# A change to a kernel

A Trainium2 kernel in raw Bass. Each change is traced through the code before it is run; then its result is given, and at the end why.

## The inputs

From the reference program:

~~~python
kernel_name = 'mk_decoder_preln_d1_seqx_r8_7954e2'
~~~

The reference program's inputs, by name, type and shape:

~~~text
x: float32 [32, 64, 128]
ctx_1024: float32 [32, 64, 128]
mask_Bx1xS2_bk0: bool [32, 1, 64]
L0_attn_wq: float32 [8, 128, 64]
L0_attn_wk: float32 [8, 128, 64]
L0_attn_wv: float32 [8, 128, 64]
L0_attn_wo: float32 [8, 64, 128]
L0_attn_w_lr: float32 [128, 2]
L0_attn_w_target: float32 [128, 128]
L0_attn_w_gates: float32 [128, 8]
L0_attn_rms_w: float32 [128]
L0_xattn_W_out: float32 [128, 128]
L0_xattn_scale: float32 []
L0_xattn_log_C: float32 []
L0_ffn_ln_gamma: float32 [128]
L0_ffn_ln_beta: float32 [128]
L0_ffn_router_w: float32 [8, 128]
L0_ffn_gate_up_w: float32 [8, 512, 128]
L0_ffn_down_w: float32 [8, 128, 256]
~~~

## The kernel

This version passes the check below. Parts that the changes do not touch are left out, as marked.

~~~python
from contextlib import ExitStack
import concourse.bass as bass
import numpy as np
from concourse import mybir
ALU = mybir.AluOpType
ACT = mybir.ActivationFunctionType
F32 = mybir.dt.float32
BF16 = mybir.dt.bfloat16
I32 = mybir.dt.int32
U8 = mybir.dt.uint8
AX_X = mybir.AxisListType.X
P = 128
BATCH, S, D = 32, 64, 128
TOK = BATCH * S
NT = TOK // P
H, DH = 8, 64
NJ = H // 2
XH, XD = 16, 8
HH = XH // 2
XC = XD + 1
E, F = 8, 256
TOPK = 2
ROW = 132
CAP = TOK + P
JOBS = TOPK * TOK // P + E - 1
SPARE = JOBS - TOPK * TOK // P
PARTS = 4
PART = NT // PARTS
SLOTS = E * CAP + SPARE * P
NOWHERE = 1 << 20
LN_EPS = 1e-5
RMS_EPS = float(np.finfo(np.float32).eps)
ROUTER_EPS = 1e-8
CLAMP = 10000.0
FAR = -1e30
C_ID = 0
C_HEAD = C_ID + P
C_BASE = C_HEAD + 8
C_REV = C_BASE + E
C_LANE = C_REV + E
C_EDGE = C_LANE + 1
C_TRI = C_EDGE + NT
C_HALF = C_TRI + E * E
C_SIDE = C_HALF + 2
C_ALL = C_SIDE + 2
def constants():
    c = np.zeros((P, C_ALL), np.float32)
    c[:, C_ID:C_ID + P] = np.eye(P)
    c[:, C_HEAD:C_HEAD + 8] = (np.arange(P)[:, None] % 64 // XD) == np.arange(8)
    c[:, C_BASE:C_BASE + E] = np.arange(E) * CAP
    c[:, C_REV:C_REV + E] = E - np.arange(E)
    c[:, C_LANE] = np.arange(P)
    c[:, C_EDGE:C_EDGE + NT] = np.arange(NT) * P
    c[:, C_TRI:C_TRI + E * E] = np.tril(np.ones((E, E))).ravel()
    c[:, C_HALF:C_SIDE] = -0.5
    c[:, C_SIDE:] = (np.arange(P)[:, None] // S) == np.arange(2)
    b = np.zeros((P, 3 * P + S), np.float32)
    b[:, 0:P] = np.eye(P)
    b[:, P:2 * P] = np.triu(np.ones((P, P)), 1)
    b[:, 2 * P:3 * P] = 1.0
    b[:, 3 * P:] = np.where(np.arange(S) > np.arange(P)[:, None] % S, FAR, 0.0)
    row = np.zeros((P, NT, TOPK), np.int32)
    row[:] = np.arange(P)[:, None, None] + P * np.arange(NT)[:, None] + TOK * np.arange(TOPK)
    tail = np.zeros((P, ROW), np.float32)
    tail[:, 130] = np.full(P, NOWHERE, np.int32).view(np.float32)
    return c, b, row, tail
def decoder_layer(nc, x, ctx, ctxT, mask, wq, wk, wv, wo, small, woutT, guT, downT, consts,
                  bconsts, rows, tail, out):
    slots = nc.dram_tensor("slots", (SLOTS, ROW), F32, kind="Internal").ap()
    results = nc.dram_tensor("results", (TOPK * TOK, D), F32, kind="Internal").ap()
    with ExitStack() as stack:
        def sb(name, shape, dt=F32):
            return stack.enter_context(nc.sbuf_tensor(name, shape, dt))
        def sem(name):
            return stack.enter_context(nc.semaphore(name))
        cst = sb("cst", [P, C_ALL])
        bcst_f = sb("bcst_f", [P, 3 * P + S])
        bcst = sb("bcst", [P, 3 * P + S], BF16)
        wq_sb = sb("wq_sb", [P, H * DH])
        wk_sb = sb("wk_sb", [P, H * DH])
        wv_sb = sb("wv_sb", [P, H * DH])
        wo_sb = sb("wo_sb", [P, NJ, D])
        small_sb = sb("small_sb", [P, H + E + 5])
        wgate_sb = small_sb[:, 0:H]
# ... lines 85 to 95 left out
        side_ok = sb("side_ok", [P, NT, 2])
        ident = cst[:, C_ID:C_ID + P]
        half = cst[:, C_HALF:C_HALF + 2]
        rev = cst[:, C_REV:C_REV + E]
        ident_b = bcst[:, 0:P]
        before_b = bcst[:, P:2 * P]
        ones_b = bcst[:, 2 * P:3 * P]
        causal_b = bcst[:, 3 * P:3 * P + S]
        warm = sb("warm", [P, 512], BF16)
        x_all = sb("x_all", [P, NT, D])
        res_all = sb("res_all", [P, NT, D])
        def two(name, shape, dt=F32):
            t = sb(name, [shape[0], 2] + shape[1:], dt)
            return [t[:, 0], t[:, 1]]
        ctx_sb = two("ctx_sb", [P, D])
        ctxT_sb = two("ctxT_sb", [P, P])
        stat = sb("stat", [P, 6])
        mv_a = two("mv_a", [P, 2])
        var_a = two("var_a", [P, 1])
        rstd_a = two("rstd_a", [P, 1])
        t_sb = two("t_sb", [P, D])
        tT_sb = two("tT_sb", [P, P])
        qT_sb = two("qT_sb", [P, NJ, P])
        kbd = two("kbd", [P, NJ, 2, 2, S])
        v_sb = two("v_sb", [P, 2, NJ, DH])
        egate = two("egate", [P, H])
        rowmax = two("rowmax", [P, H])
        probs = two("probs", [P, H, S])
        den = two("den", [P, H])
        fac = two("fac", [P, H])
        pT_sb = sb("pT_sb", [P, NJ, P])
        oT_sb = sb("oT_sb", [P, NJ, P])
        x1_sb = two("x1_sb", [P, D])
        stat1 = sb("stat1", [P, 6])
        mv1 = two("mv1", [P, 2])
        var1 = two("var1", [P, 1])
        rstd1 = two("rstd1", [P, 1])
        xq_sb = two("xq_sb", [P, D])
        qbd = sb("qbd", [P, 8, P])
        vcb = two("vcb", [P, XH, 2, XC])
        etanh = sb("etanh", [P, XH * S])
        ex_sb = two("ex_sb", [P, XH, S])
        rden = sb("rden", [P, HH, 2])
        a_sb = two("a_sb", [P, 2, HH, XD])
        aT_sb = two("aT_sb", [64, 2, 2, S])
        x2_sb = two("x2_sb", [P, D])
        stat2 = sb("stat2", [P, 6])
        mv2 = two("mv2", [P, 2])
        var2 = two("var2", [P, 2])
        rstd2 = two("rstd2", [P, 2])
        xn_sb = two("xn_sb", [P, D])
        xhat = two("xhat", [P, D])
        pay = sb("pay", [P, 2, TOPK, ROW])
        xnT_sb = two("xnT_sb", [P, P])
        logit = sb("logit", [P, 2, E])
        nmax = sb("nmax", [P, 2])
        elog = sb("elog", [P, 2, E])
        esum = sb("esum", [P, 2])
        esum1 = sb("esum1", [P, 2])
        einv = sb("einv", [P, 2])
        pr0 = sb("pr0", [P, 2, E])
        pr1 = sb("pr1", [P, 2, E])
        pr2 = sb("pr2", [P, 2, E])
        top = sb("top", [P, 2, TOPK])
        largest = sb("largest", [P, TOPK, 2, E])
        first = sb("first", [P, TOPK, 2, E])
        pick = sb("pick", [P, TOPK, 2])
        onehot = sb("onehot", [P, 2, TOPK, E])
        both_b = sb("both_b", [P, 2, E], BF16)
        total_b = sb("total_b", [P, 2, E], BF16)
        place = sb("place", [P, 2, E])
        scratch = sb("scratch", [P, 2, TOPK, E])
        slot_f = sb("slot_f", [P, 2, TOPK])
        slot_i = sb("slot_i", [P, 2 * TOPK], I32)
        bank = [stack.enter_context(nc.psum_tensor(f"bank{n}", [P, 512], F32)) for n in range(6)]
        wide = stack.enter_context(nc.psum_tensor("wide", [P, 1024], F32))
        qk_ps = bank[0][:, :].rearrange("p (j t) -> p j t", j=NJ)
        k_ps = bank[1][:, :].rearrange("p (j b k) -> p j b k", j=NJ, b=2)
        v_ps = bank[2][:, :].rearrange("p (b j e) -> p b j e", b=2, j=NJ)
        s_ps = bank[3][:, :].rearrange("p (h k) -> p h k", h=H)
        oT_ps = bank[1][:, :].rearrange("p (j t) -> p j t", j=NJ)
        tr_ps = bank[4][:, 0:2 * P]
        gate_ps = bank[4][:, 2 * P:2 * P + H]
        b5 = bank[5]
        logit_ps = b5[:, 384:384 + E]
        rank_ps = b5[:, 256:256 + 2 * E].rearrange("p (t e) -> p t e", t=2)
        ca_ps = b5[:, 0:HH * 2 * XC].rearrange("p (h b c) -> p h b c", h=HH, b=2)
        l_x0, l_x = sem("l_x0"), sem("l_x")
        warm_ready = sem("warm_ready")
        l_c, l_b, l_small = sem("l_c"), sem("l_b"), sem("l_small")
        l_qk, l_v, l_mask, l_out = sem("l_qk"), sem("l_v"), sem("l_mask"), sem("l_out")
        l_rows, l_gu, l_down, l_tail = sem("l_rows"), sem("l_gu"), sem("l_down"), sem("l_tail")
        l_ctx = [sem("l_ctx0"), sem("l_ctx1")]
        l_ctxT = [sem("l_ctxT0"), sem("l_ctxT1")]
        kbd_zeroed, zeroed, bcst_ready, xscale_ready, valid_ready = (
            sem("kbd_zeroed"), sem("zeroed"), sem("bcst_ready"),
            sem("xscale_ready"), sem("valid_ready"))
        a_stat, a_mean, a_var, a_rstd, t_ready = (
            sem("a_stat"), sem("a_mean"), sem("a_var"), sem("a_rstd"), sem("t_ready"))
        t_turned, tT_ready = sem("t_turned"), sem("tT_ready")
        q_done, k_done, v_done, gate_done = sem("q_done"), sem("k_done"), sem("v_done"), sem("gate_done")
        qT_ready, k0_ready, k1_ready, v_ready = (
            sem("qT_ready"), sem("k0_ready"), sem("k1_ready"), sem("v_ready"))
        egate_ready, s_done, max_ready, shifted, probs_ready = (
            sem("egate_ready"), sem("s_done"), sem("max_ready"), sem("shifted"), sem("probs_ready"))
        den_ready, fac_sum, fac_ready, weighed = (
            sem("den_ready"), sem("fac_sum"), sem("fac_ready"), sem("weighed"))
        p_turned, pT_ready, o_done, oT_ready, wo_done = (
            sem("p_turned"), sem("pT_ready"), sem("o_done"), sem("oT_ready"), sem("wo_done"))
        x1_ready, x1_stat, x1_mean, x1_var, x1_rstd, xq_ready = (
            sem("x1_ready"), sem("x1_stat"), sem("x1_mean"), sem("x1_var"), sem("x1_rstd"),
            sem("xq_ready"))
        xq_turned, qbd_ready, xs_done, tanh_ready, ex_ready, vcb_ready = (
            sem("xq_turned"), sem("qbd_ready"), sem("xs_done"), sem("tanh_ready"), sem("ex_ready"),
            sem("vcb_ready"))
        ca_done, rden_ready, a_ready, a_turned, aT_ready, x2_done = (
            sem("ca_done"), sem("rden_ready"), sem("a_ready"), sem("a_turned"), sem("aT_ready"),
            sem("x2_done"))
        x2_ready, x2_stat, x2_mean, x2_var, x2_rstd = (
            sem("x2_ready"), sem("x2_stat"), sem("x2_mean"), sem("x2_var"), sem("x2_rstd"))
        res_ready, xhat_ready, xn_ready, xn_turned, xnT_ready, logit_done = (
            sem("res_ready"), sem("xhat_ready"), sem("xn_ready"), sem("xn_turned"),
            sem("xnT_ready"), sem("logit_done"))
        logit_ready, nmax_ready, elog_ready = sem("logit_ready"), sem("nmax_ready"), sem("elog_ready")
        picked = [sem(f"picked{n}") for n in range(PICK_STEPS)]
        both_ready, rank_done, place_ready, at_place, slot_sum, slot_ready = (
            sem("both_ready"), sem("rank_done"), sem("place_ready"), sem("at_place"),
            sem("slot_sum"), sem("slot_ready"))
        pay_ready = sem("pay_ready")
        scattered = sem("scattered")
        total_ready = sem("total_ready")
        tail_row_ready = sem("tail_row_ready")
        count_done, table_step, table_done, table_ready = (
            sem("count_done"), sem("table_step"), sem("table_done"), sem("table_ready"))
        tails_done = sem("tails_done")
        l_job = [sem(f"l_job{k}") for k in range(RING)]
        g_turned, gT_ready, gu_done, jtanh_ready, gated, hid_ready, meta_ready = (
            sem("g_turned"), sem("gT_ready"), sem("gu_done"), sem("jtanh_ready"), sem("gated"),
            sem("hid_ready"), sem("meta_ready"))
        h_turned, hT_ready, y_done, y_ready = (
            sem("h_turned"), sem("hT_ready"), sem("y_done"), sem("y_ready"))
        y_out = [sem(f"y_out{k}") for k in range(RING)]
        l_y = [sem(f"l_y{k}") for k in range(PARTS)]
        sum_step, stored = sem("sum_step"), sem("stored")
        g_sb = [sb(f"g_sb{k}", [P, ROW]) for k in range(RING)]
        gT_sb = [sb(f"gT_sb{k}", [P, P]) for k in range(3)]
        jtanh = [sb(f"jtanh{k}", [P, F]) for k in range(3)]
        hid = [sb(f"hid{k}", [P, F]) for k in range(3)]
# ... lines 244 to 247 left out
        hT_ps = [bank[3], bank[4]]
        gT_ps = wide[:, 0:P]
        y_ps = [bank[5][:, 0:D], wide[:, 512:512 + D]]
        counts = sb("counts", [P, E])
        over = sb("over", [P, E, NT])
        tiles = sb("tiles", [P, E])
# ... lines 254 to 262 left out
        def after(eng, semaphore, tile):
            if isinstance(tile, int) and tile < 0:
                return
            eng.wait_ge(semaphore, tile + 1)
        def settle(eng):
            eng.nop(nofuse=True)
        def tiles_loop(eng, step):
            for i in range(-1, 5):
                step(i, i % 2)
            with eng.Fori(2, NT // 2 - 1) as n:
                step(n * 2 + 1, 1)
                step(n * 2 + 2, 0)
            for i in range(NT - 1, NT + 4):
                step(i, i % 2)
        def has(i, lag):
            return not isinstance(i, int) or 0 <= i - lag < NT
        def at(t3, i):
            return t3[:, bass.ds(i, 1), :].rearrange("p a b -> p (a b)")
        def last(t):
            return min(t, NT - 1) if isinstance(t, int) else t
        def fill_tails(eng, kind, part):
            eng.wait_ge(tail_row_ready, 1)
            for e in range(part * E // 2, (part + 1) * E // 2):
                r = nc.values_load(
                    tail_row[0:1, e:e + 1], engines=[kind], min_val=0, max_val=SLOTS - P,
                    skip_runtime_bounds_check_because="e * CAP + a count of at most TOK")
                eng.dma_start(slots[bass.ds(r, P), :], tail_sb[:, :]).then_inc(tails_done, 16)
        def load_results(eng, choice):
            for k in range(RING):
                eng.wait_ge(y_out[k], 16 * len(range(k, JOBS, RING)))
            y_v = results.rearrange("(c t p) d -> p c t d", p=P, c=TOPK)
            for n in range(PARTS):
                eng.dma_start(y_all[:, choice, n * PART:(n + 1) * PART, :],
                              y_v[:, choice, n * PART:(n + 1) * PART, :]).then_inc(l_y[n], 16)
        block = stack.enter_context(nc.Block())
        @block.sync
        def _(sp):
# ... lines 300 to 305 left out
            def load_ctx(t, p):
                after(sp, vcb_ready, t - 2)
                settle(sp)
                sp.dma_start(ctx_sb[p], ctx[bass.ds(t * P, P), :]).then_inc(l_ctx[p], 16)
                after(sp, xs_done, t - 2)
                settle(sp)
                sp.dma_start(ctxT_sb[p], ctxT[:, bass.ds(t * P, P)]).then_inc(l_ctxT[p], 16)
            load_ctx(0, 0)
            sp.dma_start(x_all[:, 2:NT, :], x_v[:, 2:NT, :]).then_inc(l_x, 16)
# ... lines 315 to 329 left out
            def load_job(j, k):
                after(sp, meta_ready, j - RING)
                after(sp, jtanh_ready, j - RING)
                after(sp, g_turned, j - RING)
                settle(sp)
                r = nc.values_load(
                    table[0:1, bass.ds(j, 1)], engines=[mybir.EngineType.SP], min_val=0,
                    max_val=SLOTS - P,
                    skip_runtime_bounds_check_because="a job of an expert starts within its "
                    "region, and of the others there are at most SPARE")
                sp.dma_start(g_sb[k][:, :], slots[bass.ds(r, P), :]).then_inc(l_job[k], 16)
# ... lines 341 to 355 left out
        def _(pe):
            def mm(o, l, r, start=True, stop=True, **kw):
                return pe.matmul(o, lhsT=l, rhs=r, start=start, stop=stop, **kw)
            def turn_t(t, p):
                after(pe, t_ready, t)
                after(pe, egate_ready, t - 1)
                pe.transpose(tr_ps[:, 0:P], t_sb[p], ident).then_inc(t_turned, 1)
            def project_q(t, p):
                after(pe, tT_ready, t)
                for j in range(NJ):
                    ins = mm(qk_ps[:, j, :], wq_sb[:, j * P:(j + 1) * P], tT_sb[p])
                ins.then_inc(q_done, 1)
            def project_k(t, p):
                for j in range(NJ):
                    ins = mm(bank[1][:, j * P:(j + 1) * P], wk_sb[:, j * P:(j + 1) * P], tT_sb[p])
                ins.then_inc(k_done, 1)
            def project_v(t, p):
                for b in range(2):
                    for r in range(2):
                        ins = mm(bank[2][r * 64:(r + 1) * 64, b * 256:(b + 1) * 256],
                                 tT_sb[p][:, b * S:(b + 1) * S], wv_sb[:, r * 256:(r + 1) * 256])
                ins.then_inc(v_done, 1)
            def gates(t, p):
                after(pe, aT_ready, t - 3)
                mm(gate_ps, tT_sb[p], wgate_sb[:, :]).then_inc(gate_done, 1)
            def scores(t, p):
                after(pe, k0_ready, t)
                after(pe, k1_ready, t)
                for j in range(NJ):
                    for b in range(2):
                        mm(bank[3][b * S:(b + 1) * S, j * P:(j + 1) * P],
                           qT_sb[p][:, j, b * S:(b + 1) * S],
                           kbd[p][:, j, b].rearrange("p a k -> p (a k)"), start=(j == 0),
                           stop=False, skip_group_check=True)
                mm(s_ps, ident_b, causal_b.unsqueeze(1).broadcast_to([P, H, S]), start=False,
                   skip_group_check=True).then_inc(s_done, 1)
            def turn_p(t, p):
                after(pe, weighed, t)
                after(pe, qT_ready, last(t + 1))
                pr = probs[p].rearrange("p h k -> p (h k)")
                for j in range(NJ):
                    ins = pe.transpose(qk_ps[:, j, :], pr[:, j * P:(j + 1) * P], ident)
                ins.then_inc(p_turned, 1)
            def attend(t, p):
                after(pe, pT_ready, t)
                settle(pe)
                for j in range(NJ):
                    for b in range(2):
                        for r in range(2):
                            rows = slice(r * 64, r * 64 + 64)
                            ins = mm(oT_ps[rows, j, b * S:(b + 1) * S], v_sb[p][rows, b, j, :],
                                     pT_sb[rows, j, b * S:(b + 1) * S])
                ins.then_inc(o_done, 1)
            def project_o(t, p):
                after(pe, oT_ready, t)
                after(pe, shifted, last(t + 1))
                for j in range(NJ):
                    ins = mm(bank[3][:, 0:D], oT_sb[:, j, :], wo_sb[:, j, :],
                             start=(j == 0), stop=(j == NJ - 1))
                ins.then_inc(wo_done, 1)
            def turn_xq(t, p):
                after(pe, xq_ready, t)
                after(pe, logit_ready, t - 2)
                pe.transpose(b5[:, 0:P], xq_sb[p], ident).then_inc(xq_turned, 1)
            def cross_scores(t, p):
                after(pe, qbd_ready, t)
                if isinstance(t, int):
                    pe.wait_ge(l_ctxT[p], 16 * (t // 2) + 16)
                else:
                    pe.wait_ge(l_ctxT[p], (t - p) * 8 + 16)
                settle(pe)
                for f in range(2):
                    for b in range(2):
                        ins = mm(wide[b * S:(b + 1) * S, f * 512:(f + 1) * 512],
                                 ctxT_sb[p][f * 64:(f + 1) * 64, b * S:(b + 1) * S],
                                 qbd[f * 64:(f + 1) * 64, :, b * S:(b + 1) * S])
                ins.then_inc(xs_done, 1)
            def cross_attend(t, p):
                after(pe, x2_ready, t - 1)
                after(pe, ex_ready, t)
                after(pe, vcb_ready, t)
                for h in range(XH):
                    ins = mm(b5[(h % 2) * 64:(h % 2) * 64 + 64,
                                (h // 2) * 2 * XC:(h // 2 + 1) * 2 * XC],
                             ex_sb[p][:, h, :], vcb[p][:, h].rearrange("p b c -> p (b c)"))
                ins.then_inc(ca_done, 1)
            def turn_a(t, p):
                after(pe, a_ready, t)
                if isinstance(t, int) and t == 0:
                    after(pe, tT_ready, t + 3)
                after(pe, xnT_ready, t - 1)
                settle(pe)
                for b in range(2):
                    ins = pe.transpose(tr_ps[0:64, b * P:(b + 1) * P],
                                       a_sb[p][:, b].rearrange("p h d -> p (h d)"), ident)
                ins.then_inc(a_turned, 1)
            def cross_project(t, p):
                after(pe, aT_ready, t)
                if not has(t + 1, 0):
                    after(pe, logit_ready, t - 1)
                settle(pe)
                for b in range(2):
                    for r in range(2):
                        ins = mm(b5[b * S:(b + 1) * S, 0:D], aT_sb[p][:, b, r, :],
                                 woutT_sb[:, r, :], start=(r == 0), stop=(r == 1))
                ins.then_inc(x2_done, 1)
            def turn_xn(t, p):
                after(pe, xn_ready, t)
                if has(t + 4, 0):
                    after(pe, tT_ready, t + 4)
                elif has(t + 3, 0):
                    after(pe, egate_ready, t + 3)
                else:
                    after(pe, aT_ready, t)
                pe.transpose(tr_ps[:, 0:P], xn_sb[p], ident).then_inc(xn_turned, 1)
            def route(t, p):
                after(pe, xnT_ready, t)
                if p == 0:
                    after(pe, place_ready, t - 1)
                mm(logit_ps, xnT_sb[p], routerT_sb[:, :]).then_inc(logit_done, 1)
            def rank(t):
                after(pe, both_ready, t)
                for n in range(2):
                    mm(rank_ps[:, n], before_b, both_b[:, n], stop=False)
                    if n == 1:
                        mm(rank_ps[:, n], ones_b, both_b[:, 0], start=False, stop=False)
                    mm(rank_ps[:, n], ones_b, total_b[:, 0], start=False, stop=False)
                    ins = mm(rank_ps[:, n], ones_b, total_b[:, 1], start=False)
                ins.then_inc(rank_done, 2)
            def keep_warm(n, dst):
                for _ in range(n):
                    mm(dst, warm[:, 0:P], warm[:, :])
            free_bank = wide[:, 512:1024]
            pe.wait_ge(warm_ready, 1)
            keep_warm(9, free_bank)
            def step(i, p):
                q = 1 - p
                drain = isinstance(i, int) and NT <= i < NT + 2
                if isinstance(i, int) and i < 0:
                    pe.wait_ge(l_c, 16)
                if isinstance(i, int) and i == 0:
                    keep_warm(8, free_bank)
                    pe.wait_ge(l_qk, 32)
                    pe.wait_ge(l_v, 16)
                    pe.wait_ge(l_small, 16)
                    pe.wait_ge(bcst_ready, 1)
                if isinstance(i, int) and i == 1:
                    pe.wait_ge(zeroed, 3)
                    pe.wait_ge(l_out, 32)
                if has(i, 0):
                    project_q(i, p)
                if has(i, 4):
                    route(i - 4, p)
                if has(i, 0):
                    project_k(i, p)
                    gates(i, p)
                if has(i, 1):
                    turn_p(i - 1, q)
                if drain:
                    keep_warm(4 if i == NT else 7, bank[2][:, :])
                if has(i, 2):
                    turn_xq(i - 2, p)
                if has(i, 0):
                    scores(i, p)
                if isinstance(i, int) and 0 <= i < 2:
                    keep_warm(5, free_bank)
                if drain:
                    keep_warm(3 if i == NT else 6, bank[2][:, :])
                if has(i, 2):
                    cross_scores(i - 2, p)
                if has(i, 3):
                    cross_project(i - 3, q)
                if has(i, 1):
                    attend(i - 1, q)
                if has(i, 0):
                    project_v(i, p)
                if has(i, -1):
                    turn_t(i + 1, q)
                if drain:
                    keep_warm(3 if i == NT else 9, bank[2][:, :])
                if has(i, 2):
                    cross_attend(i - 2, p)
                if has(i, 3):
                    turn_xn(i - 3, q)
                if has(i, 1):
                    project_o(i - 1, q)
                if has(i, 2):
                    turn_a(i - 2, p)
                if p == 1 and has(i, 4):
                    rank(i - 4)
            tiles_loop(pe, step)
            pe.wait_ge(total_ready, NT)
            pe.wait_ge(place_ready, NT)
            mm(rank_ps[:, 0], ones_b, total_b[:, 0], stop=False)
            mm(rank_ps[:, 0], ones_b, total_b[:, 1], start=False).then_inc(count_done, 1)
            pe.wait_ge(table_step, TABLE_STEPS)
            for c in range(2):
                ins = mm(bank[3][0:1, c * P:(c + 1) * P], jval[:, c:c + 1], ident)
            ins.then_inc(table_done, 1)
            pe.wait_ge(table_ready, 1)
            keep_warm(12, bank[2][:, :])
            pe.wait_ge(l_gu, 16)
            pe.wait_ge(l_down, 16)
            def turn_g(j, k, lot):
                after(pe, gT_ready, j - 1)
                pe.wait_ge(l_job[k], lot * 16 + 16)
                pe.transpose(gT_ps, g_sb[k][:, 0:D], ident).then_inc(g_turned, 1)
            def gate_up(j, k, e):
                if not job(j, -1):
                    after(pe, gT_ready, j)
                mm(gu_ps[k % 3][:, :], gT_sb[k % 3][:, :], at(guT_sb, e)).then_inc(gu_done, 1)
            def turn_h(j, k):
                after(pe, hid_ready, j)
                for f in range(2):
                    ins = pe.transpose(hT_ps[k % 2][:, f * P:(f + 1) * P],
                                       hid[k % 3][:, f * P:(f + 1) * P], ident)
                ins.then_inc(h_turned, 1)
            def down(j, k, e):
                after(pe, hT_ready, j)
                if not job(j, -1):
                    after(pe, y_ready, j - 2)
                for f in range(2):
                    ins = mm(y_ps[k % 2], hT_sb[k % 3][:, f, :],
                             downT_sb[:, bass.ds(e, 1), f, :].rearrange("p a d -> p (a d)"),
                             start=(f == 0), stop=(f == 1))
                ins.then_inc(y_done, 1)
            def expert(j):
                return nc.values_load(
                    table[0:1, bass.ds(j + P, 1)], engines=[mybir.EngineType.PE], min_val=0,
                    max_val=E - 1,
                    skip_runtime_bounds_check_because="made on the chip as min(sum of flags, E - 1)")
# ... lines 587 to 602 left out
        def _(act):
            for dst, src, done in ((cst, consts, l_c), (wk_sb, wk, l_qk),
                                   (wo_sb, wo, l_out), (woutT_sb, woutT, l_out),
                                   (mask_sb, mask, l_mask), (rows_sb, rows, l_rows)):
                act.dma_start(dst[:], src).then_inc(done, 16)
            def copy(o, i):
                return nc.scalar.activation(o, i, ACT.Copy)
            def turn_t(t, p):
                after(act, t_turned, t)
                nc.scalar.activation(tT_sb[p], tr_ps[:, 0:P], ACT.Copy,
                                     scale=vecs[:, 0:1]).then_inc(tT_ready, 1)
            def evacuate(t, p):
                after(act, q_done, t)
                copy(qT_sb[p], qk_ps).then_inc(qT_ready, 1)
                after(act, k_done, t)
                copy(kbd[p][64:128, :, :, 1], k_ps[64:128]).then_inc(k1_ready, 1)
            def gates(t, p):
                after(act, gate_done, t)
                nc.scalar.activation(egate[p], gate_ps, ACT.Exp, scale=-1.0).then_inc(egate_ready, 1)
            def evacuate_v(t, p):
                after(act, v_done, t)
                copy(v_sb[p], v_ps).then_inc(v_ready, 1)
            def softmax(t, p):
                after(act, shifted, t)
                nc.scalar.activation(probs[p], probs[p], ACT.Exp,
                                     scale=float(DH ** -0.5)).then_inc(probs_ready, 1)
            def turn_p(t):
                after(act, p_turned, t)
                copy(pT_sb[:, :, :], qk_ps).then_inc(pT_ready, 1)
            def turn_o(t):
                after(act, o_done, t)
                copy(oT_sb[:, :, :], oT_ps).then_inc(oT_ready, 1)
            def cross_tanh(t, p):
                after(act, xs_done, t)
                nc.scalar.activation(etanh[:, :], wide[:, :], ACT.Tanh,
                                     scale=xscale[:, 0:1]).then_inc(tanh_ready, 1)
            def cross_exp(t, p):
                after(act, tanh_ready, t)
                nc.scalar.activation(ex_sb[p].rearrange("p h q -> p (h q)"), etanh[:, :], ACT.Exp,
                                     scale=xscale[:, 1:2]).then_inc(ex_ready, 1)
            def turn_a(t, p):
                after(act, a_turned, t)
                copy(aT_sb[p].rearrange("p b r q -> p (b r q)"), tr_ps[0:64, :]).then_inc(aT_ready, 1)
            def turn_xn(t, p):
                after(act, xn_turned, t)
                nc.scalar.activation(xnT_sb[p], tr_ps[:, 0:P], ACT.Identity, bias=vecs[:, 2:3],
                                     scale=vecs[:, 1:2]).then_inc(xnT_ready, 1)
            def router_exp(t, p):
                after(act, nmax_ready, t)
                if p == 0 and not (isinstance(t, int) and t < 2):
                    act.wait_ge(picked[2], t)
                nc.scalar.activation(elog[:, p], logit[:, p], ACT.Exp, bias=nmax[:, p:p + 1],
                                     accum_out=esum[:, p:p + 1]).then_inc(elog_ready, 1)
# ... lines 656 to 689 left out
            def gate(j, k, kk):
                after(act, gu_done, j)
                nc.scalar.activation(jtanh[k][:, :], gu_ps[k][:, 0:F], ACT.Tanh,
                                     scale=g_sb[kk][:, D:D + 1]).then_inc(jtanh_ready, 1)
            def turn_h(j, k):
                after(act, h_turned, j)
                after(act, y_done, j - 3)
                copy(hT_sb[k % 3][:, :, :].rearrange("p f t -> p (f t)"),
                     hT_ps[k % 2][:, 0:F]).then_inc(hT_ready, 1)
            def turn_g(j, k):
                after(act, g_turned, j)
                after(act, gu_done, j - 3)
                nc.scalar.activation(gT_sb[k][:, :], gT_ps, ACT.Identity, bias=vecs[:, 2:3],
                                     scale=vecs[:, 1:2]).then_inc(gT_ready, 1)
            def job_step(i, k, lot):
                if job(i, -1):
                    turn_g(i + 1, (k + 1) % 3)
                if job(i, 0):
                    gate(i, k % 3, k)
                if job(i, 1):
                    turn_h(i - 1, k - 1)
# ... lines 711 to 713 left out
        def _(dve):
            def aggregate(mv, st, st_ready, mv_ready, t):
                after(dve, st_ready, t)
                settle(dve)
                nc.vector.bn_aggr(mv, st).then_inc(mv_ready, 1)
            def x_stats(t):
                if isinstance(t, int) and t == 0:
                    dve.wait_ge(l_x0, 16)
                if isinstance(t, int) and t == 2:
                    dve.wait_ge(l_x, 16)
                nc.vector.bn_stats(stat[:, :], at(x_all, t)).then_inc(a_stat, 1)
            def x_mean(t, p):
                aggregate(mv_a[p], stat[:, :], a_stat, a_mean, t)
            def x_var(t, p):
                after(dve, a_mean, t)
                nc.vector.tensor_scalar(var_a[p], mv_a[p][:, 1:2], 1.0 + RMS_EPS, RMS_EPS * LN_EPS,
                                        ALU.mult, ALU.add).then_inc(a_var, 1)
            def normalize(t, p):
                after(dve, a_rstd, t)
                after(dve, t_turned, t - 2)
                nc.vector.tensor_scalar(t_sb[p], at(x_all, t), mv_a[p][:, 0:1], rstd_a[p][:, 0:1],
                                        ALU.subtract, ALU.mult).then_inc(t_ready, 1)
            def evacuate(t, p):
                after(dve, k_done, t)
                nc.vector.tensor_copy(kbd[p][0:64, :, :, 0], k_ps[0:64]).then_inc(k0_ready, 1)
            def row_max(t, p):
                after(dve, s_done, t)
                nc.vector.tensor_reduce(rowmax[p], s_ps, AX_X, ALU.max).then_inc(max_ready, 1)
            def shift(t, p):
                after(dve, max_ready, t)
                after(dve, p_turned, t - 2)
                nc.vector.tensor_tensor(probs[p], s_ps, rowmax[p].unsqueeze(2).broadcast_to([P, H, S]),
                                        ALU.subtract).then_inc(shifted, 1)
            def sum_probs(t, p):
                after(dve, probs_ready, t)
                nc.vector.tensor_reduce(den[p], probs[p], AX_X, ALU.add).then_inc(den_ready, 1)
            def factor(t, p):
                after(dve, den_ready, t)
                after(dve, egate_ready, t)
                nc.vector.scalar_tensor_tensor(out=den[p], in0=egate[p], scalar=1.0, in1=den[p],
                                               op0=ALU.add, op1=ALU.mult).then_inc(fac_sum, 1)
            def invert(t, p):
                after(dve, fac_sum, t)
                nc.vector.reciprocal(fac[p], den[p]).then_inc(fac_ready, 1)
            def weigh(t, p):
                after(dve, fac_ready, t)
                nc.vector.tensor_tensor(probs[p], probs[p], fac[p].unsqueeze(2).broadcast_to([P, H, S]),
                                        ALU.mult).then_inc(weighed, 1)
            def residual1(t, p):
                after(dve, wo_done, t)
                nc.vector.tensor_tensor(x1_sb[p], bank[3][:, 0:D], at(x_all, t),
                                        ALU.add).then_inc(x1_ready, 1)
            def take_x1_stats(t, p):
                after(dve, x1_ready, t)
                nc.vector.bn_stats(stat1[:, :], x1_sb[p]).then_inc(x1_stat, 1)
            def take_x1_mean(t, p):
                aggregate(mv1[p], stat1[:, :], x1_stat, x1_mean, t)
            def x1_variance(t, p):
                after(dve, x1_mean, t)
                nc.vector.tensor_scalar(var1[p], mv1[p][:, 1:2], LN_EPS, None,
                                        ALU.add).then_inc(x1_var, 1)
            def cross_query(t, p):
                after(dve, x1_rstd, t)
                after(dve, xq_turned, t - 2)
                nc.vector.tensor_scalar(xq_sb[p], x1_sb[p], mv1[p][:, 0:1], rstd1[p][:, 0:1],
                                        ALU.subtract, ALU.mult).then_inc(xq_ready, 1)
            def spread_query(t, p):
                after(dve, xq_turned, t)
                after(dve, xs_done, t - 1)
                nc.vector.tensor_tensor(
                    qbd[:, :, :], b5[:, 0:P].unsqueeze(1).broadcast_to([P, 8, P]),
                    cst[:, C_HEAD:C_HEAD + 8].unsqueeze(2).broadcast_to([P, 8, P]),
                    ALU.mult).then_inc(qbd_ready, 1)
            def cross_invert(t, p):
                after(dve, ca_done, t)
                nc.vector.reciprocal(rden[:, :, :], ca_ps[:, :, :, XD]).then_inc(rden_ready, 1)
            def cross_weigh(t, p):
                after(dve, rden_ready, t)
                after(dve, a_turned, t - 2)
                for b in range(2):
                    ins = nc.vector.tensor_tensor(
                        a_sb[p][:, b], ca_ps[:, :, b, 0:XD],
                        rden[:, :, b:b + 1].broadcast_to([P, HH, XD]), ALU.mult)
                ins.then_inc(a_ready, 1)
            def residual2(t, p):
                after(dve, x2_done, t)
                after(dve, res_ready, t - 2)
                nc.vector.tensor_tensor(x2_sb[p], b5[:, 0:D], x1_sb[p], ALU.add).then_inc(x2_ready, 1)
            def take_x2_stats(t, p):
                after(dve, x2_ready, t)
                nc.vector.bn_stats(stat2[:, :], x2_sb[p]).then_inc(x2_stat, 1)
            def take_x2_mean(t, p):
                aggregate(mv2[p], stat2[:, :], x2_stat, x2_mean, t)
            def x2_variance(t, p):
                after(dve, x2_mean, t)
                nc.vector.tensor_scalar(var2[p][:, 0:1], mv2[p][:, 1:2], LN_EPS, None, ALU.add)
                nc.vector.tensor_scalar(var2[p][:, 1:2], mv2[p][:, 1:2], 1.0 + LN_EPS,
                                        LN_EPS * LN_EPS, ALU.mult, ALU.add).then_inc(x2_var, 1)
            def norm_x(t, p):
                after(dve, x2_rstd, t)
                after(dve, xn_turned, t - 2)
                after(dve, pay_ready, t - 2)
                nc.vector.tensor_scalar(xn_sb[p], x2_sb[p], mv2[p][:, 0:1], rstd2[p][:, 1:2],
                                        ALU.subtract, ALU.mult).then_inc(xn_ready, 1)
            def norm_xhat(t, p):
                nc.vector.tensor_scalar(xhat[p], x2_sb[p], mv2[p][:, 0:1], rstd2[p][:, 0:1],
                                        ALU.subtract, ALU.mult).then_inc(xhat_ready, 1)
            def clip_logits(t, p):
                after(dve, logit_done, t)
                nc.vector.tensor_scalar(logit[:, p], logit_ps, -CLAMP, CLAMP, ALU.max,
                                        ALU.min).then_inc(logit_ready, 1)
            def max_logit(t, p):
                after(dve, logit_ready, t)
                nc.vector.tensor_reduce(nmax[:, p:p + 1], logit[:, p], AX_X, ALU.max,
                                        negate=True).then_inc(nmax_ready, 1)
            rev2 = rev.unsqueeze(1).broadcast_to([P, 2, E])
            def choose(t, n):
                if n == 0:
                    after(dve, elog_ready, t + 1)
                    ins = nc.vector.tensor_scalar(esum1[:, :], esum[:, :], ROUTER_EPS, None, ALU.add)
                else:
                    after(dve, picked[n - 1], t + 1)
                if n == 1:
                    ins = nc.vector.reciprocal(einv[:, :], esum1[:, :])
                elif n == 2:
                    ins = nc.vector.tensor_tensor(
                        pr0[:, :, :], elog[:, :, :],
                        einv[:, :].unsqueeze(2).broadcast_to([P, 2, E]), ALU.mult)
                elif n == 3:
                    ins = nc.vector.tensor_scalar(pr1[:, :, :], pr0[:, :, :], ROUTER_EPS, 1.0,
# ... lines 844 to 848 left out
                elif n > 0:
# ... lines 850 to 853 left out
                    elif m == 1:
                        ins = nc.vector.tensor_tensor(
                            largest[:, k], pr[:, :, :],
                            top[:, :, k].unsqueeze(2).broadcast_to([P, 2, E]), ALU.is_ge)
                    elif m == 2:
                        ins = nc.vector.tensor_tensor(first[:, k], largest[:, k], rev2, ALU.mult)
                    elif m == 3:
                        ins = nc.vector.tensor_reduce(pick[:, k], first[:, k], AX_X, ALU.max)
                    else:
                        ins = nc.vector.tensor_tensor(
                            onehot[:, :, k], rev2, pick[:, k].unsqueeze(2).broadcast_to([P, 2, E]),
                            ALU.is_equal)
                ins.then_inc(picked[n], 2)
            def chosen(t):
                after(dve, picked[PICK_STEPS - 1], t + 1)
                nc.vector.tensor_tensor(both_b[:, :, :], onehot[:, :, 0], onehot[:, :, 1],
                                        ALU.add).then_inc(both_ready, 2)
            def row_extras(t):
                if not (isinstance(t, int) and t < 2):
                    dve.wait_ge(scattered, t * 32)
                nc.vector.tensor_scalar(pay[:, :, :, D], top[:, :, :], 0.5, None, ALU.mult)
                nc.vector.scalar_tensor_tensor(out=pay[:, :, :, D + 1], in0=top[:, :, :],
                                               scalar=0.5, in1=top[:, :, :], op0=ALU.mult,
                                               op1=ALU.mult)
                nc.vector.tensor_copy(pay[:, :, :, D + 2].bitcast(I32), rows_sb[:, bass.ds(t, 2), :])
            def place_rows(t, n):
                if n == 0:
                    after(dve, rank_done, t + 1)
                    nc.vector.tensor_tensor(
                        place[:, :, :], rank_ps,
                        cst[:, C_BASE:C_BASE + E].unsqueeze(1).broadcast_to([P, 2, E]),
                        ALU.add).then_inc(place_ready, 2)
                    after(dve, both_ready, t + 1)
# ... lines 887 to 906 left out
            def step(i, p):
                q = 1 - p
                if isinstance(i, int) and i == 0:
# ... lines 910 to 912 left out
                    dve.wait_ge(l_small, 16)
                    nc.vector.tensor_scalar(xscale[:, 0:1], scal[:, 0:1], float(1 / np.sqrt(XD)),
                                            None, ALU.mult).then_inc(xscale_ready, 1)
                if isinstance(i, int) and i == 1:
                    dve.wait_ge(l_c, 16)
# ... lines 918 to 921 left out
                    nc.vector.tensor_tensor(
                        side_ok[:, :, :], valid[:, :].unsqueeze(2).broadcast_to([P, NT, 2]),
                        cst[:, C_SIDE:C_SIDE + 2].unsqueeze(1).broadcast_to([P, NT, 2]),
                        ALU.mult).then_inc(valid_ready, 1)
                if isinstance(i, int) and i == 3:
# ... lines 927 to 929 left out
                def route(*steps):
                    if pair:
                        for n in steps:
                            choose(i - 5, n)
                def to_slots(n):
                    if n == 0:
                        if pair:
                            place_rows(i - 5, n)
                    elif p == 0 and has(i, 5):
                        place_rows(i - 6, n)
# ... lines 940 to 1020 left out
            def chain(ins):
                n[0] += 1
                ins.then_inc(table_step, 1)
                dve.wait_ge(table_step, n[0])
            dve.wait_ge(count_done, 1)
            lane = cst[:, C_LANE:C_LANE + 1]
            chain(nc.vector.tensor_copy(counts[:, :], b5[:, 256:256 + E]))
            nc.vector.tensor_tensor(tail_row[:, :], counts[0:1, :], cst[0:1, C_BASE:C_BASE + E],
                                    ALU.add).then_inc(tail_row_ready, 1)
            chain(nc.vector.tensor_tensor(
                over[:, :, :], counts[:, :].unsqueeze(2).broadcast_to([P, E, NT]),
                cst[:, C_EDGE:C_EDGE + NT].unsqueeze(1).broadcast_to([P, E, NT]), ALU.is_gt))
            chain(nc.vector.tensor_reduce(tiles[:, :], over[:, :, :], AX_X, ALU.add))
            chain(nc.vector.tensor_tensor(
                cumw[:, :, :], cst[:, C_TRI:C_TRI + E * E].rearrange("p (a b) -> p a b", a=E),
                tiles[:, :].unsqueeze(1).broadcast_to([P, E, E]), ALU.mult))
            chain(nc.vector.tensor_reduce(cum[:, :], cumw[:, :, :], AX_X, ALU.add))
            chain(nc.vector.tensor_scalar(past[:, :], cum[:, :], lane, None, ALU.is_le))
            chain(nc.vector.tensor_tensor(skip[:, :], past[:, :], tiles[:, :], ALU.mult))
            chain(nc.vector.tensor_reduce(jsum[:, 0:1], past[:, :], AX_X, ALU.add))
            chain(nc.vector.tensor_reduce(jsum[:, 1:2], skip[:, :], AX_X, ALU.add))
            chain(nc.vector.tensor_scalar(jval[:, 2:3], jsum[:, 1:2], lane, float(-P),
                                          ALU.subtract, ALU.mult))
            chain(nc.vector.tensor_scalar(jval[:, 1:2], jsum[:, 0:1], float(E - 1), None, ALU.min))
            chain(nc.vector.scalar_tensor_tensor(out=jval[:, 0:1], in0=jsum[:, 0:1],
                                                 scalar=float(CAP), in1=jval[:, 2:3],
# ... lines 1047 to 1050 left out
            def gate(j, k):
                after(dve, jtanh_ready, j)
                nc.vector.scalar_tensor_tensor(out=jtanh[k][:, :], in0=jtanh[k][:, :], scalar=1.0,
                                               in1=gu_ps[k][:, 0:F], op0=ALU.add,
                                               op1=ALU.mult).then_inc(gated, 1)
                after(dve, gated, j)
                after(dve, h_turned, j - 3)
                nc.vector.tensor_tensor(hid[k][:, :], jtanh[k][:, :], gu_ps[k][:, F:2 * F],
                                        ALU.mult).then_inc(hid_ready, 1)
            def keep_meta(j, k):
                after(dve, g_turned, j)
                nc.vector.tensor_copy(meta[k][:, :], g_sb[k][:, D + 1:D + 3]).then_inc(meta_ready, 1)
            def scale(j, k, lot):
                after(dve, y_done, j)
                after(dve, meta_ready, j)
                if not (isinstance(j, int) and j < RING):
                    dve.wait_ge(y_out[k], lot * 16)
                nc.vector.tensor_scalar(y_sb[k][:, :], y_ps[k % 2], meta[k][:, 0:1], None,
                                        ALU.mult).then_inc(y_ready, 1)
            def job_step(i, k, lot):
                if job(i, 0):
                    if not (isinstance(i, int) and i < RING):
                        dve.wait_ge(y_out[k], lot * 16)
                    keep_meta(i, k)
                    gate(i, k % 3)
                if job(i, 2):
                    scale(i - 2, (k - 2) % RING, lot - (1 if k < 2 else 0))
# ... lines 1078 to 1087 left out
        def _(pool):
            def power(dst, src, semaphore):
                nc.gpsimd.tensor_tensor(dst, src, half[:, 0:dst.shape[1]], ALU.pow).then_inc(semaphore, 1)
# ... lines 1091 to 1093 left out
            def values(t, p):
# ... lines 1095 to 1098 left out
                after(pool, ca_done, t - 2)
                ok = at(side_ok, t).unsqueeze(1)
                nc.gpsimd.tensor_tensor(
                    vcb[p][:, :, :, 0:XD],
                    ctx_sb[p].rearrange("p (h d) -> p h d", h=XH).unsqueeze(2).broadcast_to([P, XH, 2, XD]),
                    ok.unsqueeze(3).broadcast_to([P, XH, 2, XD]), ALU.mult)
                ins = nc.gpsimd.tensor_copy(vcb[p][:, :, :, XD], ok.broadcast_to([P, XH, 2]))
                ins.then_inc(vcb_ready, 1)
            def scatter(t):
                after(pool, slot_ready, t)
                after(pool, pay_ready, t)
                settle(pool)
                for n in range(2):
                    for k in range(TOPK):
                        c = n * TOPK + k
                        nc.gpsimd.indirect_dma_start(
                            slots, bass.IndirectOffsetOnAxis(slot_i[:, c:c + 1], 0),
                            pay[:, n, k, :], None, bounds_check=SLOTS - 1,
                            oob_is_err=False).then_inc(scattered, 16)
            def step(i, p):
# ... lines 1119 to 1143 left out
                if p == 0 and has(i, 3):
# ... lines 1145 to 1148 left out
                    for n in range(2):
                        nc.gpsimd.tensor_copy(
                            pay[:, n, :, 0:D],
                            xn_sb[n].unsqueeze(1).broadcast_to([P, TOPK, D])).then_inc(pay_ready, 1)
                if isinstance(i, int) and i == NT + 3:
                    scatter(i - 4)
            tiles_loop(pool, step)
            def job_step(i, k, lot):
                if job(i, 2):
                    kk = (k - 2) % RING
                    after(pool, y_ready, i - 2)
                    settle(pool)
                    nc.gpsimd.indirect_dma_start(
                        results, bass.IndirectOffsetOnAxis(meta[kk][:, 1:2].bitcast(I32), 0),
                        y_sb[kk][:, :], None, bounds_check=TOPK * TOK - 1,
                        oob_is_err=False).then_inc(y_out[kk], 16)
            jobs_loop(pool, job_step)
PICK_STEPS = 15
TABLE_STEPS = 12
RING = 6
def job(i, lag):
    return not isinstance(i, int) or 0 <= i - lag < JOBS
def jobs_loop(eng, step):
    for i in range(-1, RING):
        step(i, i % RING, i // RING)
    with eng.Fori(1, (JOBS - 1) // RING) as lot:
        for k in range(RING):
            step(lot * RING + k, k, lot)
    for i in range((JOBS - 1) // RING * RING, JOBS + 2):
        step(i, i % RING, i // RING)
def kernel(**inputs):
    import concourse.bacc as bacc
    from concourse.bass_utils import run_bass_kernel_spmd
    a = {k: np.asarray(v) for k, v in inputs.items()}
    c, b, row, tail = constants()
    ctx = a["ctx_1024"].reshape(TOK, D)
    arrays = {
# ... lines 1186 to 1192 left out
        "wo": a["L0_attn_wo"].reshape(NJ, 2 * DH, D).transpose(1, 0, 2),
        "small": np.concatenate([
            a["L0_attn_w_gates"], a["L0_ffn_router_w"].T, a["L0_attn_rms_w"].reshape(D, 1),
            a["L0_ffn_ln_gamma"].reshape(D, 1), a["L0_ffn_ln_beta"].reshape(D, 1),
            np.broadcast_to(np.stack([a["L0_xattn_scale"], a["L0_xattn_log_C"]]), (P, 2))], axis=1),
        "woutT": a["L0_xattn_W_out"].reshape(D, HH, 2, XD).transpose(1, 3, 2, 0).reshape(64, 2, D),
        "guT": a["L0_ffn_gate_up_w"].transpose(2, 0, 1),
        "downT": a["L0_ffn_down_w"].reshape(E, D, 2, P).transpose(3, 0, 2, 1),
        "consts": c,
        "bconsts": b,
        "rows": row,
        "tail": tail,
    }
    nc = bacc.Bacc("TRN2", target_bir_lowering=False, num_devices=1)
    feed, args = {}, []
    for name, value in arrays.items():
        value = np.ascontiguousarray(value)
        feed[f"in_{name}"] = value
        args.append(nc.dram_tensor(f"in_{name}", value.shape, mybir.dt.from_np(value.dtype),
                                   kind="ExternalInput").ap())
    args.append(nc.dram_tensor("out_y", (TOK, D), F32, kind="ExternalOutput").ap())
    decoder_layer(nc, *args)
    r = run_bass_kernel_spmd(nc, [feed], core_ids=[0])
    return r.results[0]["out_y"].reshape(BATCH, S, D)
~~~

## The check

Each version is built for the chip and then run in the instruction-level simulator with its race detector on. The run must end, and the outputs must be finite and agree with the reference within bounds. A version can fail by a data race, a semaphore race, a deadlock, NaN or inf, wrong values, a read of memory that it has not written, or a refusal by the build. The simulator fills memory that was never written with NaN and refuses most reads of bytes that still belong to an earlier tile. The race detector takes semaphore waits and drains, with what follows from them, as order. Queue order serves between TensorE's matmuls and transposes, except in the row-tile case below; on another engine it does not order a compute instruction's write after an earlier compute instruction's read, whatever the distance. It also counts as data races, when nothing orders them, two engines on one PSUM bank and 32-partition quadrant, reads included; two matmuls from different row tiles of one tiling mode into one bank and quadrant; and two Pool instructions in which different Q7 cores both read or both write the same 16 partitions, the cores being counted from each operand's start partition. A wait on an engine's compute instruction covers its earlier compute instructions. Most reads of SBUF or PSUM bytes last written under another tensor's name are refused, padding included.

## Change 1, to the kernel above

~~~diff
--- before.py
+++ after.py
@@ -17,6 +17,7 @@
 NJ = H // 2
 XH, XD = 16, 8
 HH = XH // 2
+HG = 4
 XC = XD + 1
 E, F = 8, 256
 TOPK = 2
@@ -35,7 +36,7 @@
 FAR = -1e30
 C_ID = 0
 C_HEAD = C_ID + P
-C_BASE = C_HEAD + 8
+C_BASE = C_HEAD + HG
 C_REV = C_BASE + E
 C_LANE = C_REV + E
 C_EDGE = C_LANE + 1
@@ -46,7 +47,7 @@
 def constants():
     c = np.zeros((P, C_ALL), np.float32)
     c[:, C_ID:C_ID + P] = np.eye(P)
-    c[:, C_HEAD:C_HEAD + 8] = (np.arange(P)[:, None] % 64 // XD) == np.arange(8)
+    c[:, C_HEAD:C_HEAD + HG] = (np.arange(P)[:, None] % 32 // XD) == np.arange(HG)
     c[:, C_BASE:C_BASE + E] = np.arange(E) * CAP
     c[:, C_REV:C_REV + E] = E - np.arange(E)
     c[:, C_LANE] = np.arange(P)
@@ -131,7 +132,7 @@
         var1 = two("var1", [P, 1])
         rstd1 = two("rstd1", [P, 1])
         xq_sb = two("xq_sb", [P, D])
-        qbd = sb("qbd", [P, 8, P])
+        qbd = sb("qbd", [P, HG, P])
         vcb = two("vcb", [P, XH, 2, XC])
         etanh = sb("etanh", [P, XH * S])
         ex_sb = two("ex_sb", [P, XH, S])
@@ -205,6 +206,7 @@
         x1_ready, x1_stat, x1_mean, x1_var, x1_rstd, xq_ready = (
             sem("x1_ready"), sem("x1_stat"), sem("x1_mean"), sem("x1_var"), sem("x1_rstd"),
             sem("xq_ready"))
+        xs_half = sem("xs_half")
         xq_turned, qbd_ready, xs_done, tanh_ready, ex_ready, vcb_ready = (
             sem("xq_turned"), sem("qbd_ready"), sem("xs_done"), sem("tanh_ready"), sem("ex_ready"),
             sem("vcb_ready"))
@@ -417,6 +419,14 @@
                 after(pe, xq_ready, t)
                 after(pe, logit_ready, t - 2)
                 pe.transpose(b5[:, 0:P], xq_sb[p], ident).then_inc(xq_turned, 1)
+            def head_group(p, g):
+                rows = slice(g * 32, g * 32 + 32)
+                w = HG * S
+                for b in range(2):
+                    ins = mm(wide[b * S:(b + 1) * S, g * w:(g + 1) * w],
+                             ctxT_sb[p][rows, b * S:(b + 1) * S], qbd[rows, :, b * S:(b + 1) * S],
+                             tile_position=(g * 32, b * S))
+                return ins
             def cross_scores(t, p):
                 after(pe, qbd_ready, t)
                 if isinstance(t, int):
@@ -424,12 +434,12 @@
                 else:
                     pe.wait_ge(l_ctxT[p], (t - p) * 8 + 16)
                 settle(pe)
-                for f in range(2):
-                    for b in range(2):
-                        ins = mm(wide[b * S:(b + 1) * S, f * 512:(f + 1) * 512],
-                                 ctxT_sb[p][f * 64:(f + 1) * 64, b * S:(b + 1) * S],
-                                 qbd[f * 64:(f + 1) * 64, :, b * S:(b + 1) * S])
-                ins.then_inc(xs_done, 1)
+                head_group(p, 0)
+                head_group(p, 2).then_inc(xs_half, 1)
+            def cross_scores_rest(t, p):
+                after(pe, xs_half, t)
+                head_group(p, 1)
+                head_group(p, 3).then_inc(xs_done, 1)
             def cross_attend(t, p):
                 after(pe, x2_ready, t - 1)
                 after(pe, ex_ready, t)
@@ -525,6 +535,8 @@
                     cross_scores(i - 2, p)
                 if has(i, 3):
                     cross_project(i - 3, q)
+                if has(i, 2):
+                    cross_scores_rest(i - 2, p)
                 if has(i, 1):
                     attend(i - 1, q)
                 if has(i, 0):
@@ -781,8 +793,8 @@
                 after(dve, xq_turned, t)
                 after(dve, xs_done, t - 1)
                 nc.vector.tensor_tensor(
-                    qbd[:, :, :], b5[:, 0:P].unsqueeze(1).broadcast_to([P, 8, P]),
-                    cst[:, C_HEAD:C_HEAD + 8].unsqueeze(2).broadcast_to([P, 8, P]),
+                    qbd[:, :, :], b5[:, 0:P].unsqueeze(1).broadcast_to([P, HG, P]),
+                    cst[:, C_HEAD:C_HEAD + HG].unsqueeze(2).broadcast_to([P, HG, P]),
                     ALU.mult).then_inc(qbd_ready, 1)
             def cross_invert(t, p):
                 after(dve, ca_done, t)
~~~

### Trace

1. Hunks in order.
- `HG = 4` is new.
- `C_BASE` becomes `C_HEAD + HG`, so `cst` loses 4 columns.
- The head mask is now `% 32 // XD` against `arange(HG)`.
- `qbd` shrinks to `[P, 4, P]`.
- Semaphore `xs_half` is added.
- `head_group(p, g)` does two matmuls with K=32 into `wide`, with an explicit `tile_position`.
- `cross_scores` issues groups 0 and 2 and increments `xs_half`. `cross_scores_rest` waits on it, issues groups 1 and 3 and increments `xs_done`.
- In PE's `step`, the rest goes after `cross_project(i - 3)` and before `attend(i - 1)`.
- `spread_query` builds 4 slices instead of 8.

2. Constants. `C_HEAD` is 128, `C_BASE` was 136 and is now 132, `C_REV` 140, `C_LANE` 148, `C_EDGE` 149, `C_TRI` 165, `C_HALF` 229, `C_SIDE` 231, `C_ALL` 233. Every printed use is by name, and both `sb("cst", [P, C_ALL])` and the host array use `C_ALL`. The slice `C_HEAD:C_HEAD + HG` covers 128..131 and does not touch `C_BASE`. Nothing stale is read.

3. Head arithmetic. Before, head `f*8+h` landed at `wide` columns `f*512 + h*64 + q`. Now group g, slice h' lands at `g*256 + h'*64 + q`, which is `(g*4+h')*64 + q`. Head 5 is g=1, h'=1, column 320; the old form was f=0, h=5, also 320. Head 15 gives 768+192=960 both ways. For g=1, partition 40 has 40 % 32 // 8 = 1, so it belongs to h'=1, and 40 // 8 = 5, the same head. The contraction over 32 rows holds the 8 channels of the head and 24 masked products; the dropped rows were masked zeros. Values stay the same.

4. Shapes. The left operand `ctxT_sb[p][rows, b*64:(b+1)*64]` is [32, 64]. The right, `qbd[rows, :, b*64:(b+1)*64]`, is [32, 4, 64], so N=256. The output is 64 partitions by 256 fp32, 1 KiB. Groups 0 and 1 fill the first bank of `wide`, groups 2 and 3 the second; no output crosses a bank. `spread_query` writes [P, 4, 128] from inputs broadcast to that same shape, so all four slices are defined before the matmuls read them.

5. Is the tile position legal? The Trainium skill on TensorE requires the row position to match the operands' start partition at 0/32/64/96 and the column position to match the output's start. Here rows are g*32 for both SBUF operands, and columns are 0 or 64 with output partitions 0 or 64. The tile is 32 rows by 64 columns. The same skill describes row and column packing as composing, but does not name this particular 32x64 pairing. Positions agree; a small builder uncertainty remains.

6. Do two row tiles meet in one bank and quadrant? Groups 0 and 1 are row tiles 0 and 32 in the first bank, on the same output quadrants; queue order does not serve there. Between them stands `after(pe, xs_half, t)`, a wait for t+1. The increment is attached to group 2's last matmul, and a wait on an engine's compute instruction covers its earlier compute instructions, group 0 included. Group 2 and group 3 are separated by the same wait. Groups 0 and 2 use different banks, as do 1 and 3. Within a group, b=0 and b=1 share a row tile and write different quadrants.

7. Across tiles: group 1 of t and group 0 of t+1 share the first bank. `cross_scores(t+1)` waits for `qbd_ready` t+2, and `spread_query(t+1)` first waits `after(dve, xs_done, t)`. `xs_done` comes from group 3's last matmul, after group 1. That chain orders the pair, and likewise group 3 of t with group 2 of t+1. It also keeps `qbd` from being overwritten while any of the four groups reads it.

8. Counts of `xs_half`: t=0 raises it to 1 and waits for 1; t=7 to 8, waits for 8; t=15 to 16, waits for 16. There is one increment per tile, and the next one is issued by the same sequencer after the wait. The loop body passes an expression and `after` adds 1, as for other semaphores. No semaphore race and no self-deadlock.

9. First-matmul bits. Each matmul has `start=True, stop=True`. Group 1 clears the first bank's bits on quadrants it writes, but the Trainium skill on PSUM says only bits are cleared, not data. Group 0 is finished and nothing accumulates onto it, so ACT's later read of `wide` sees both halves.

10. Readers of `wide`. `cross_tanh(t)` waits `xs_done`, which now follows all eight matmuls. The next overwrite, groups 0 and 2 of t+1, is issued after `cross_attend(t)`, which waits `ex_ready` t+1; `cross_exp` itself waits `tanh_ready`. Thus the early half cannot strike ACT's read. SP reloads `ctxT_sb[p]` for t+2 only after `xs_done` of t, so the late groups' reads are covered. The earlier `keep_warm` writes to `free_bank` use K=128, a different tiling mode, and TensorE queue order serves.

11. Could moving `xs_done` behind `cross_project(i-3)` form a cycle? PE now needs `aT_ready` for tile i-3 before signalling scores of i-2. If ACT waited for `xs_done` of i-2 before copying `aT` of i-3, both would stall. ACT's `step` is left out. However, PE's `gates(i)` already waits `aT_ready, t - 3` ahead of `cross_scores(i-2)` in every step with i < 16, so that ACT order would already have hung. In steps 16 and 17 `gates` is absent; the printed lines do not show ACT's drain order, but the same relative order in its step function gives no cycle. The extra `logit_ready` wait in `cross_project` applies only at t=15, i=18, where no cross scores remain.

12. Work placed between the halves. `cross_project(i-3)` writes `b5`, not `wide`, at row tile 0, and still follows the `qbd_ready` wait that finishes DVE's read of the transposed query. `attend(i-1)` follows the rest and writes bank 1. Neither shares a bank with a neighbouring group. `xs_half` adds one semaphore, and SBUF use falls.

13. Weighing: the riskiest new access is group 1 writing the first bank of `wide` after group 0 from another row tile; `after(pe, xs_half, t)` closes it. The residual risks are the unseen ACT order in the two drain steps and acceptance of the 32x64 tile. No fault follows from the printed lines, so the forecast is that it passes.

Verdict before the run: it passes the check (chance of passing: 88 in 100).

### Result

The version passed the check. It also gave the right result on a Trainium2 chip.

## Why change 1 passed

A near version failed with a data race:

~~~text
PsumBankConflict: PSUM bank conflict (core 0): PE WRITE(wide) and the earlier PE WRITE(wide) both use PSUM bank 6, partitions 0-31, and nothing orders them: the earlier instruction is PE instruction #122 and engine PE is only synchronized with PE instructions through #112. PSUM collision: two Tensor Engine matmuls from different row tiles (stationary operands at SBUF partitions 0 and 32, tiling mode 32x64) write the same PSUM bank quadrant (partitions 0-63 and 0-63) without ordering. The PE array runs different row tiles of one tiling mode concurrently; on trn2 this is NRT error 1004 (PSUM_COLLISION) at 4 or more fp32 columns per matmul and silently wrong sums at 1-2 columns.
[cut]
~~~

From that version to this one (the hunks that bear on the fault; one other is left out):

~~~diff
--- before.py
+++ after.py
@@ -208,4 +207,5 @@
             sem("x1_ready"), sem("x1_stat"), sem("x1_mean"), sem("x1_var"), sem("x1_rstd"),
             sem("xq_ready"))
+        xs_half = sem("xs_half")
         xq_turned, qbd_ready, xs_done, tanh_ready, ex_ready, vcb_ready = (
             sem("xq_turned"), sem("qbd_ready"), sem("xs_done"), sem("tanh_ready"), sem("ex_ready"),
@@ -420,4 +420,12 @@
                 after(pe, logit_ready, t - 2)
                 pe.transpose(b5[:, 0:P], xq_sb[p], ident).then_inc(xq_turned, 1)
+            def head_group(p, g):
+                rows = slice(g * 32, g * 32 + 32)
+                w = HG * S
+                for b in range(2):
+                    ins = mm(wide[b * S:(b + 1) * S, g * w:(g + 1) * w],
+                             ctxT_sb[p][rows, b * S:(b + 1) * S], qbd[rows, :, b * S:(b + 1) * S],
+                             tile_position=(g * 32, b * S))
+                return ins
             def cross_scores(t, p):
                 after(pe, qbd_ready, t)
@@ -427,11 +435,10 @@
                     pe.wait_ge(l_ctxT[p], (t - p) * 8 + 16)
                 settle(pe)
-                w = HG * S
-                for g, b in ((0, 0), (1, 1), (2, 0), (3, 1), (1, 0), (0, 1), (3, 0), (2, 1)):
-                    rows = slice(g * 32, g * 32 + 32)
-                    ins = mm(wide[b * S:(b + 1) * S, g * w:(g + 1) * w],
-                             ctxT_sb[p][rows, b * S:(b + 1) * S], qbd[rows, :, b * S:(b + 1) * S],
-                             tile_position=(g * 32, b * S))
-                ins.then_inc(xs_done, 1)
+                head_group(p, 0)
+                head_group(p, 2).then_inc(xs_half, 1)
+            def cross_scores_rest(t, p):
+                after(pe, xs_half, t)
+                head_group(p, 1)
+                head_group(p, 3).then_inc(xs_done, 1)
             def cross_attend(t, p):
                 after(pe, x2_ready, t - 1)
@@ -529,4 +536,6 @@
                 if has(i, 3):
                     cross_project(i - 3, q)
+                if has(i, 2):
+                    cross_scores_rest(i - 2, p)
                 if has(i, 1):
                     attend(i - 1, q)
~~~

The weak place is `wide`. A 2 KiB bank now takes two head groups: 0 and 1 fill columns 0..511, 2 and 3 fill 512..1023. Groups 0 and 1 are row tiles 0 and 32, and both write the quadrants of partitions 0-63 and then 64-127. The Trainium skill on PSUM says two TensorE writes from different row tiles of one tiling mode into one bank and quadrant collide, and the check does not let queue order serve there.

What keeps it right is `after(pe, xs_half, t)` in `cross_scores_rest`. The increment sits on the last matmul of `head_group(p, 2)`, and a wait on an engine's compute instruction covers its earlier compute instructions, so groups 0 and 2 are finished before 1 and 3 start. Inside each half the two groups use different banks. `xs_done`, through `spread_query` and `qbd_ready`, orders the next tile.

The near version issued all eight matmuls in the order `((0, 0), (1, 1), (2, 0), (3, 1), (1, 0), (0, 1), (3, 0), (2, 1))` with no wait between. Its message names row tiles at SBUF partitions 0 and 32, mode 32x64, bank 6, partitions 0-63. That is likely `(0, 0)` against `(1, 0)`: spacing them four apart orders nothing.

The trace in hindsight. Step 6 decided it, with step 7 for the next tile. Step 11 is right that the `logit_ready` wait in `cross_project` applies only at t=15, i=18: `if not has(t + 1, 0)` holds for t=15 alone. Its claim about steps 16 and 17 rests on ACT's left-out step order, as it says. Step 10's "K=128, a different tiling mode" is also sound. 

The pass settles step 5's doubt that the build might refuse the 32x64 tile, and step 11's doubt about a hang in the two drain steps. The chip run gave the right result as well.

To carry over. When a contraction is split into row tiles, list for each PSUM bank and 32-partition quadrant which row tiles write it, and look for a wait or an explicit drain between any two of one tiling mode; spacing them apart in issue order is not enough.
